# A change to a kernel

A Trainium2 kernel in raw Bass. Each change is traced through the code before it is run; then its result is given, and at the end why.

## The inputs

From the reference program:

~~~python
kernel_name = 'mk_recurrent_d2_jaxref_r8_fd8f37'
~~~

The reference program's inputs, by name, type and shape:

~~~text
L0_attn_x: float32 [4, 512, 512]
L0_attn_wq: float32 [512, 512]
L0_attn_wk: float32 [512, 128]
L0_attn_wv: float32 [512, 128]
L0_attn_wo: float32 [512, 512]
L0_ffn_W_gate: float32 [512, 8]
L0_ffn_b_gate: float32 [8]
L0_ffn_W_e: float32 [8, 512, 512]
L0_ffn_b_e: float32 [8, 512]
L1_attn_Lambda_ri: float32 [64, 2]
L1_attn_p_ri: float32 [64, 2]
L1_attn_q_ri: float32 [64, 2]
L1_attn_Vc_ri: float32 [64, 64, 2]
L1_attn_Ct_ri: float32 [1, 64, 2]
L1_attn_Bp: float32 [64, 1]
L1_attn_D: float32 [1]
L1_attn_log_step: float32 [1]
L1_ffn_weight: float32 [512, 512]
L1_ffn_weight_scale_inv: float32 [4, 4]
L1_ffn_bias: float32 [512]
~~~

## The kernel

This version passes the check below. Parts that the changes do not touch are left out, as marked.

~~~python
from contextlib import ExitStack
import numpy as np
import concourse.bass as bass
from concourse import mybir
from concourse.alu_op_type import AluOpType as ALU
ACT = mybir.ActivationFunctionType
AX = mybir.AxisListType
F32 = mybir.dt.float32
BF16 = mybir.dt.bfloat16
U32 = mybir.dt.uint32
F32R = mybir.dt.float32r
I32 = mybir.dt.int32
P = 128
NB, S, D = 4, 512, 512
KB = D // P
TPB = S // P
NT = NB * TPB
H, HD, KV = 32, 16, 8
R = H // KV
E, TOPK = 8, 2
NS = 64
MT = NT * TOPK + E - 1
# ... lines 23 to 25 left out
VW = 32
KVG = 2 * KV * HD + E
NQK = KB + 1
HALF = R // 2
BLOCKS = [(j, t) for j in range(TPB) for t in range(j, TPB)]
PAIRED = [((0, 0), (0, 1)), ((0, 2), (0, 3)), ((2, 2), (2, 3)), ((1, 1), (3, 3)), ((1, 2), (1, 3))]
ORDER = [0, 2, 3, 1]
# ... lines 33 to 39 stand in the diff
    token_tile = 0
# ... lines 41 to 44 left out
    work, at = {}, 0
    for b in range(NB):
        for h, counts in enumerate(QUARTERS[b]):
# ... lines 48 to 59 left out
    first, last, at = times_of(0), times_of(KB - 1), {}
# ... lines 61 to 104 left out
def due(n):
    return not isinstance(n, int) or n > 0
def nth(b, u):
    return b * (TPB // 2) + u // 2 + 1
# ... lines 109 to 115 left out
    def one(self):
        self.k += 1
        return 1
    def count(self):
        n = self.base + self.k
        assert n > 0
        return n if self.loop is None else (self.loop - self.start) * self.per + n
# ... lines 123 to 132 left out
def build(nc, x_d, wq_d, wk_d, wv_d, wo_d, wg_d, bg_d, we_d, be_d, lam_d, p_d, q_d, vct_d, ct_d, bp_d, dd_d,
          step_d, wft_d, sc_d, bf_d, const_d, dft_d, out_d):
    ctx = ExitStack()
    with ctx:
        def sb(name, shape, dt=F32):
            return ctx.enter_context(nc.sbuf_tensor(name, shape, dt))
        def ps(name, shape, dt=F32):
            return ctx.enter_context(nc.psum_tensor(name, shape, dt))
        def sem(name):
            return ctx.enter_context(nc.semaphore(name))
# ... lines 143 to 147 left out
        qk_d = nc.dram_tensor("turned_parts", [NB, 2, NQK * P, S], F32).ap()
# ... lines 149 to 154 left out
        def const(name):
            return cst[:, COLS[name][0]:COLS[name][1]]
        ident = const("ident")
        ident_b = sb("ident_b", [P, P], BF16)
        tri_b = sb("tri_b", [P, P], BF16)
        ones_b = sb("ones_b", [P, P], BF16)
# ... lines 161 to 166 left out
        wo = wq
        starts["s_tok"] = aligned(nc.sbuf_base)
        s_tok = sb("s_tok", [P, NB, TPB, D])
        kt = sb("kt", [P, 2, 2, S], F32R)
# ... lines 171 to 173 left out
        iota_b = sb("iota_b", [P, P], BF16)
# ... lines 175 to 187 left out
        def take(shape, dt=F32, restart=None):
            if restart is not None:
                used[0] = restart
            n = int(np.prod(shape[1:]))
            words = n if dt in (F32, U32, I32) else (n + 1) // 2
            a = arena[:, used[0]:used[0] + words]
            used[0] += words
            assert used[0] <= NAR, used[0]
            if dt != F32:
                a = a.bitcast(dt)
            names = "abcdef"[:len(shape) - 1]
            if len(shape) > 2:
                a = a.rearrange(f"p ({' '.join(names)}) -> p {' '.join(names)}",
                                **{m: k for m, k in zip(names, shape[1:])})
            return a
        bank = [ps(f"bank{i}", [P, D])[:, :] for i in range(6)]
        bank67 = ps("bank67", [P, 2 * D])
        bank += [bank67[:, 0:D], bank67[:, D:2 * D]]
        qk_turned = bank67[:, 0:NQK * P].rearrange("p (k t) -> p k t", k=NQK)
        def parts(name, shape, space, word):
            return nc.alloc_sbuf_tensor_at(name, shape, F32R, offset=starts[space] + 4 * word)
# ... lines 209 to 216 left out
        a_xt = sems("a_xt", 2)
        a_xl = sems("a_xl", 2)
        a_high, a_low = sem("a_high"), sem("a_low")
        a_q = sems("a_q", 2)
        a_kvg = sems("a_kvg", 2)
        a_rope = sems("a_rope", 2)
        a_add = sems("a_add", 2)
        a_v = sem("a_v")
        a_qt, a_qh, a_ql = sem("a_qt"), sem("a_qh"), sem("a_ql")
        a_ps = sems("a_ps", 2)
# ... lines 227 to 232 stand in the diff
        take([P, 2, KB, P])
        proj_high, proj_low = (parts(name, [P, KB * (D + KVG)], space, word)
# ... lines 235 to 248 left out
        ps_t, ps_q, ps_kvg = bank[0:2], bank[2:4], bank[4:6]
# ... lines 250 to 265 left out
        RB_AT = 10496 + S + TPB * 2 * R * HD
        assert used[0] <= RB_AT - 2 * D
        xl = parts("xl", [P, 2, KB, P], "arena", RB_AT - 2 * D)
        picks = take([P, TOPK, NT, E], restart=RB_AT)
        first, second = picks[:, 0], picks[:, 1]
        take([P, 3, NT, E])
        pos = take([P, NT, E])
        chosen_b = take([P, NT, E], BF16)
        tiles_of, end_a, end_b = (take([P, E]) for _ in range(3))
# ... lines 275 to 281 stand in the diff
        of_place = take([P, TOPK * NT, P], BF16)
        assert used[0] <= 16640, used[0]
        r_chosen = sem("r_chosen")
# ... lines 285 to 293 stand in the diff
            dst = qk_d[b].rearrange("c (k p) t -> p c k t", p=P)[:, :, :, 2 * P * half:2 * P * (half + 1)]
            e.dma_start(dst, qk_parts[:, half].bitcast(F32)).then_inc(a_ps[half], 16)
        def sp_a(e):
# ... lines 297 to 313 left out
            for b in range(NB):
                for u in range(TPB):
                    store_and_load(b, u, b < NB - 1)
                    if u == 0 and b > 1:
# ... lines 318 to 325 stand in the diff
            def prepare(b, u):
# ... lines 327 to 335 left out
                    v.tensor_copy(iota_b[:, :], const("iota")).then_inc(dve_steps, st.one())
# ... lines 337 to 377 left out
            def low(b, u):
# ... lines 379 to 387 stand in the diff
                    e.wait_ge((a_q if name == "q" else a_kvg)[u % 2], nth(b, u))
                    x4 = src[u % 2][:, 0:w].rearrange("p (h d c) -> p h c d", h=heads, c=2)
                    for i, table in enumerate(("cos", "sin")):
# ... lines 391 to 396 stand in the diff
                    e.wait_ge(s4_be, 1)
# ... lines 398 to 400 left out
            def turned_low(b, u):
                e.wait_ge(a_qh, b * TPB + u + 1)
                high, low = (qk_parts[:, u // 2, c, :, (u % 2) * P:(u % 2 + 1) * P] for c in (0, 1))
                v.tensor_tensor(low, qk_turned, high.bitcast(F32), ALU.subtract).then_inc(a_ql, 1)
# ... lines 405 to 407 left out
            def sequence(b, more):
                for u in range(TPB):
                    if u == 3:
                        turned_low(b, 0)
# ... lines 412 to 420 stand in the diff
                        ranks(b - 1, u)
# ... lines 422 to 435 left out
            st.leave(1, NB - 1)
# ... lines 437 to 462 stand in the diff
# ... lines 463 to 594 left out
                g.tensor_tensor(rstd[:, u, :], rstd[:, u, :], const("half"), ALU.pow).then_inc(pool_steps, st.one())
# ... lines 596 to 637 left out
        def load_expert(e, x):
            for n in range(KB):
                e.dma_start(w_e[32 * n:32 * (n + 1), x], we_d[x].rearrange("(i k r) n -> i r k n", i=KB, k=KB)[n]).then_inc(e_load, 16)
        def act_a(e):
# ... lines 642 to 651 left out
            def high_parts(w, parts_of_w):
                for k in range(KB):
                    nc.scalar.copy(parts_of_w[0][:, k, :], w[:, k, :]).then_inc(a_high, 1)
            def lift(b, u):
# ... lines 656 to 662 stand in the diff
            def turned_high(b, u):
                e.wait_ge(a_qt, b * TPB + u + 1)
                if due(at := b * 16):
                    e.wait_ge(a_ps[u // 2], at)
                high = qk_parts[:, u // 2, 0, :, (u % 2) * P:(u % 2 + 1) * P]
                nc.scalar.copy(high, qk_turned).then_inc(a_qh, 1)
# ... lines 669 to 673 left out
            def sequence(b, more):
                for u in range(TPB):
# ... lines 676 to 680 left out
                    behind(b, u, 2, turned_high)
# ... lines 682 to 691 stand in the diff
                    if not due(b) and u == 3:
                        e.wait_ge(s4_load, 128)
                        nc.scalar.activation(inv_step, log_step, ACT.Exp, scale=-1.0).then_inc(s4_step, 1)
# ... lines 695 to 702 left out
            with e.Fori(1, NB - 1) as b:
# ... lines 704 to 716 stand in the diff
            def turn(b, u):
                e.wait_ge(a_xn[u % 2], nth(b, u))
# ... lines 719 to 725 stand in the diff
                if due(at := b * TPB + u):
                    e.wait_ge(a_ql, at)
                for k in range(NQK):
                    i = t.transpose(qk_turned[:, k, :], qk_tok[:, u % 2, k * P:(k + 1) * P], ident)
# ... lines 730 to 740 stand in the diff
                                e.wait_ge(a_low, first_block + k + 1)
                            for x, part in ((xh, 0), (xl, 0), (xh, 1)):
# ... lines 743 to 748 stand in the diff
                            elif due(b):
# ... lines 750 to 756 left out
# ... lines 757 to 777 stand in the diff
                v.tensor_tensor(out, a, b, op).then_inc(dve_steps, st.one())
                e.wait_ge(dve_steps, st.count())
            def total(out, a):
# ... lines 781 to 788 stand in the diff
            lower = compared[:, 0:E * E].rearrange("p (e j) -> p e j", e=E)
# ... lines 790 to 798 left out
# ... lines 799 to 806 stand in the diff
            shape = [P, TOPK * NT, MT]
            v.tensor_tensor(of_tile[:, :, 0, :], slot_q.rearrange("p k n -> p (k n)").unsqueeze(2).to_broadcast(shape),
                            const("i128m")[:, 0:MT].unsqueeze(1).to_broadcast(shape), ALU.is_equal).then_inc(dve_steps, st.one())
# ... lines 810 to 812 left out
# ... lines 813 to 832 stand in the diff
            v.tensor_copy(slots_i.rearrange("p t m -> p (t m)"), quarters).then_inc(r_slot_rows, 1)
        def dve_experts(e, st):
# ... lines 835 to 842 left out
            v.tensor_scalar(eid_f, eid_f, float(E - 1), None, ALU.min).then_inc(dve_steps, st.one())
            e.wait_ge(dve_steps, st.count())
            v.tensor_copy(eid_i[:, :], eid_f[0:1, :]).then_inc(r_eid, 1)
# ... lines 846 to 854 stand in the diff
            t = nc.tensor
# ... lines 856 to 862 stand in the diff
            t = nc.tensor
# ... lines 864 to 870 stand in the diff
        take([P, 2, 2, HALF, S], restart=0)
        pt = take([P, 2, len(BLOCKS), HALF, P], restart=4352)
        vb = take([P, TPB, KV, VW])
        NG = KV
# ... lines 875 to 900 left out
# ... lines 901 to 906 stand in the diff
        b_tm, b_me, b_mr = sem("b_tm"), sem("b_me"), sem("b_mr")
        b_s1, b_m, b_mx = sem("b_s1"), sem("b_m"), sem("b_mx")
        b_s2, b_e, b_sel, b_pv = sem("b_s2"), sem("b_e"), sem("b_sel"), sem("b_pv")
        b_o, b_on, b_o2 = sem("b_o"), sem("b_on"), sem("b_o2")
# ... lines 911 to 913 left out
        NJ = len(BLOCKS)
        ROWS = 3 * HD
        NLD = 2 * 3 * 2
        SELECT_AFTER = [max(n for n in range(NJ) if (j, j) in PAIRED[n // 2]) + 1 for j in range(TPB)]
        VALUES_AFTER = [max(n for n in range(NJ) for t in range(j, TPB) if (j, t) in PAIRED[n // 2]) + 1 for j in range(TPB)]
        VALUES_OF = [max(ORDER.index(j) for j, _ in pair) + 1 for pair in PAIRED]
        S1_BANK = (bank[0], bank[1], bank[5])
        S2_BANK = (bank[2], bank[3], bank[6])
        m_be = sem("m_be")
        def nth_of(per, b, h, k):
# ... lines 924 to 929 stand in the diff
                e.wait_ge(a_ps[half], 16 * (b + 1))
            if due(at := nth_of(NJ, b, h, -2 * NJ)):
                e.wait_ge(b_s2, at)
# ... lines 933 to 941 left out
            q_rows = qk_d[b][:, R * HD * h:R * HD * (h + 2), :].rearrange("c (g s i r) t -> c s i g (r t)", g=2, s=2, r=HALF)
            k_rows = qk_d[b][:, D + HD * h:D + HD * (h + 2), :].rearrange("c (g i) t -> c i g t", g=2)
# ... lines 944 to 950 stand in the diff
            at = 64 * s + ROWS
            e.dma_start(qt[at:at + 2, h // 2 % 2, h % 2].bitcast(F32), m_rows[8 * TPB // 2 * s:8 * TPB // 2 * (s + 1), :]).then_inc(b_mr, 16)
        def pool_b(e, st):
            g = nc.gpsimd
            def values(b):
                if due(at := nth_of(4, b, 0, 0)):
                    e.wait_ge(b_pv, at)
                e.wait_ge(a_v, (b + 1) * TPB)
                alone(e)
                g.tensor_copy(vb[:, :, :, 0:HD], v_tok[:, b].rearrange("p t (h d) -> p t h d", h=KV)).then_inc(b_v, 1)
# ... lines 961 to 966 left out
            def gather(m, of_quarters=range(KB)):
                if m > 1:
                    e.wait_ge(m_xt, m - 1)
                else:
                    for u in range(TPB):
                        e.wait_ge(a_store[u], 16 * NB)
                    e.wait_ge(r_slot_rows, 1)
                alone(e)
                for n in of_quarters:
                    e.indirect_dma_start(xg[m % 2][:, n * P:(n + 1) * P], None, xn_q,
                                         bass.IndirectOffsetOnAxis(ap=slots_i[:, n, m:m + 1], axis=0)).then_inc(m_x[m % 2], 16)
            def bias_parts(parts):
                e.wait_ge(be_load, 48)
                for part in parts:
                    rows = slice(32 * part, 32 * part + E)
                    for cut in range(part + 1):
# ... lines 983 to 986 left out
                        if cut < part:
                            alone(e)
                            g.tensor_tensor(be_f[rows, :], be_f[rows, :], be3[rows, :], ALU.subtract).then_inc(m_be, 1)
                            done[0] += 1
                            e.wait_ge(m_be, done[0])
# ... lines 992 to 1005 stand in the diff
                    for m in before:
                        gather(m + 2, (2, 3))
                    if (b, h) == (NB - 1, NG - 1):
# ... lines 1009 to 1020 stand in the diff
# ... lines 1021 to 1024 left out
        def maxima(e, b, h, n):
            v = nc.vector
            s, kind = first_half(n)
# ... lines 1028 to 1034 stand in the diff
                w = P * (q + 1)
                part = scores_in[:, at:at + w]
                i = v.tensor_tensor_reduce(out=part, in0=part, in1=const("mask")[:, S - w:], scale=1.0, scalar=LOWEST, op0=ALU.add, op1=ALU.max,
                                           accum_out=row_max[:, HALF * s + r, q:q + 1])
                at += w
            i.then_inc(b_m, 1)
        def maxima_parts(e, st, b, h):
            v = nc.vector
            e.wait_ge(b_m, nth_of(NJ, b, h, NJ))
            if due(at := nth_of(1, b, h, 0)):
                e.wait_ge(b_tm, at)
            e.wait_ge(dve_steps, st.count())
            rows = row_max.rearrange("p (s r) t -> p s (r t)", s=2)
            v.tensor_scalar(m_parts[:, :, 0], rows, -1.0, None, ALU.mult).then_inc(dve_steps, st.one())
            e.wait_ge(dve_steps, st.count())
            v.scalar_tensor_tensor(out=m_parts[:, :, 1], in0=rows, scalar=-1.0, in1=m_parts[:, :, 0].bitcast(F32),
                                   op0=ALU.mult, op1=ALU.subtract).then_inc(b_mx, 1)
        def maxima_rows(e, b, h):
            e.wait_ge(b_tm, nth_of(1, b, h, 1))
            if due(at := nth_of(32, b, h, 0)):
                e.wait_ge(b_mr, at)
            nc.vector.tensor_copy(m_rows, S1_BANK[nth_of(NJ, b, h, NJ + 2) % 3][0:2 * 2 * HALF * TPB, 0:P]).then_inc(b_me, 1)
        def dve_b(e, st):
# ... lines 1058 to 1076 left out
            def finish(b, h):
                rows_of(b, h)
                normalise(b, h)
                if h % 2:
                    pair_rows(b, h // 2)
            def expert_x(m):
                e.wait_ge(m_x[m % 2], 16 * KB * (m // 2 + 1))
                if m > 1:
                    e.wait_ge(m_y, m - 1)
# ... lines 1086 to 1092 stand in the diff
                        if following:
# ... lines 1094 to 1110 left out
                    if b == 0 and h in (2, 3):
# ... lines 1112 to 1133 stand in the diff
                    e.wait_ge(m_st[m % 2], 16 * (m // 2))
                a.activation(yo[:, m % 2, :], bank[7], ACT.Relu).then_inc(m_ye, 1)
            def results(b, h, *gaps):
                for kind, n in ended(b, h, *gaps):
                    if kind == "x":
                        expert_y(n)
# ... lines 1140 to 1163 stand in the diff
                    for half in range(2):
                        e.wait_ge(a_ps[half], 16 * NB)
            for u in range(2):
                gate(e, 0, u)
        def scores(e, of_first, g1, of_second, g2):
            for n in range(max(len(of_first), len(of_second))):
                if g1 is not None and n < len(of_first):
                    scores_1(e, *g1, of_first[n])
                if g2 is not None and n < len(of_second):
                    scores_2(e, *g2, of_second[n])
# ... lines 1174 to 1191 stand in the diff
        def scores_2(e, b, h, n):
            t = nc.tensor
# ... lines 1194 to 1204 stand in the diff
            def keys(j):
# ... lines 1206 to 1214 left out
        def turn_maxima(e, b, h):
            t = nc.tensor
# ... lines 1217 to 1239 stand in the diff
                if n > 0:
                    kind, done = UNITS[n - 1]
                    e.wait_ge(m_ye if kind == "x" else b_s, done + 1)
# ... lines 1243 to 1248 stand in the diff
                        expert_of(0)
# ... lines 1250 to 1263 left out
            def quarters(b, h, gap):
                for n, k in WORK[b, h, gap]:
# ... lines 1266 to 1270 left out
                    else:
# ... lines 1272 to 1278 stand in the diff
                    quarters(b, h, 0)
                    scores(e, (5, 6, 7), following, (3, 4, 5), (b, h))
                    quarters(b, h, 1)
# ... lines 1282 to 1288 stand in the diff
                    if following:
                        turn_maxima(e, *following)
# ... lines 1291 to 1297 stand in the diff
            return project
        def sp_b(e):
# ... lines 1300 to 1304 left out
            def go(b):
                for h in range(NG):
# ... lines 1307 to 1313 left out
                    if (b, h) == (NB - 1, 3):
                        e.wait_ge(b_v, NB)
                        for half in range(2):
# ... lines 1317 to 1335 stand in the diff
        c_y = w_e[:, 2:4].rearrange("p e (t k) d -> p (e t) k d", k=TOPK)
# ... lines 1337 to 1417 left out
                g.tensor_tensor(c_rstd[:, u, :], c_mv[:, u, 1:2], const("half"), ALU.pow).then_inc(c_root[u % 2], 1)
# ... lines 1419 to 1669 left out
~~~

## The check

Each version is built for the chip and then run in the instruction-level simulator with its race detector on. The run must end, and the outputs must be finite and agree with the reference within bounds. A version can fail by a data race, a semaphore race, a deadlock, NaN or inf, wrong values, a read of memory that it has not written, or a refusal by the build. The simulator fills memory that was never written with NaN and refuses most reads of bytes that still belong to an earlier tile. The race detector takes semaphore waits and drains, with what follows from them, as order. Queue order serves between TensorE's matmuls and transposes, except in the row-tile case below; on another engine it does not order a compute instruction's write after an earlier compute instruction's read, whatever the distance. It also counts as data races, when nothing orders them, two engines on one PSUM bank and 32-partition quadrant, reads included; two matmuls from different row tiles of one tiling mode into one bank and quadrant; and two Pool instructions in which different Q7 cores both read or both write the same 16 partitions, the cores being counted from each operand's start partition. A wait on an engine's compute instruction covers its earlier compute instructions. Most reads of SBUF or PSUM bytes last written under another tensor's name are refused, padding included.

## Change 1, to the kernel above

~~~diff
--- before.py
+++ after.py
@@ -33,7 +33,8 @@
 GAPS = 5
 PLAN = ("x" * 13 + "oxooxo" + "x" * 7 + "xooxoo" + "x" * 7 + "xooxoo" + "x" * 6)
 SIX, EIGHT = (2, 1, 1, 1, 1), (2, 2, 1, 1, 2)
-SIZES = [(0, 0, 0, 2, 2)] + [SIX, SIX, EIGHT] * 9 + [SIX, EIGHT, (2, 2, 1, 1, 0), (0,) * GAPS]
+NONE = (0,) * GAPS
+SIZES = [NONE, (0, 0, 0, 2, 2)] + [SIX, EIGHT] * 12 + [SIX, SIX] + [SIX, EIGHT, (2, 2, 1, 1, 0), NONE]
 QUARTERS = [SIZES[KV * b:KV * (b + 1)] for b in range(NB)]
 def schedule():
     units, tile = [], 0
@@ -227,6 +228,8 @@
         dve_steps, pool_steps = sem("dve_steps"), sem("pool_steps")
         qk_tok = s_tok.rearrange("p b t d -> p (b t d)")[:, 0:2 * NQK * P].rearrange("p (u n) -> p u n", u=2)
         qk_parts = parts("qk_parts", [P, 2, 2, NQK, 2 * P], "s_tok", 2 * NQK * P)
+        qt_first = parts("qt_first", [P, HALF, S], "s_tok", 2 * NQK * P + 2 * 2 * NQK * 2 * P)
+        assert 2 * NQK * P + 2 * 2 * NQK * 2 * P + HALF * S <= NB * TPB * D
         xin = take([P, TPB, D], restart=0)
         xn = take([P, 2, D])
         xh = parts("xh", [P, 2, KB, P], "arena", used[0])
@@ -275,7 +278,7 @@
         slot_f = take([P, TOPK, NT])
         slot_q = take([P, TOPK, NT])
         slot_r = take([P, TOPK, NT], U32)
-        slot_p = take([P, TOPK, NT], BF16)
+        slot_p = take([P, TOPK, NT])
         eid_f = take([P, MT])
         compared = arena[:, RB_AT + 2 * NT * E:RB_AT + 2 * NT * E + MT * E]
         of_tile = take([P, TOPK * NT, 2, MT], BF16)
@@ -285,9 +288,17 @@
         r_count = sem("r_count")
         r_eid = sem("r_eid")
         r_tile = sem("r_tile")
-        r_place = sem("r_place")
+        r_place, r_place_diff, r_place_high, r_slots = sem("r_place"), sem("r_place_diff"), sem("r_place_high"), sem("r_slots")
         r_back = sem("r_back")
         r_tokens, r_slot_rows = sem("r_tokens"), sem("r_slot_rows")
+        ahead_of, count_of = bank[7][:, P:2 * P], bank[7][:, 2 * P:2 * P + E]
+        of_slot = bank[7][:, 2 * P + E:2 * P + E + 2 * MT]
+        turned_tokens = bank[7][:, 2 * P + E + 2 * MT:2 * P + E + 2 * MT + KB * MT]
+        assert 2 * P + E + 2 * MT + KB * MT <= D
+        ON_DVE = TOPK * NT // 2
+        def turned_x(b, u):
+            return ps_t[0 if isinstance(b, int) and b == NB - 1 else u % 2]
+        AHEAD = ((0, 1, 2), (3, 4, 5), (6, 7, 8), (9,))
         block = ctx.enter_context(nc.Block())
         def store_parts(e, b, half):
             e.wait_ge(a_ql, b * TPB + 2 * half + 2)
@@ -318,8 +329,10 @@
                         store_parts(e, b - 2, 1)
                     if u == 2 and b > 0:
                         store_parts(e, b - 1, 0)
+                    if (b, u) == (NB - 2, TPB - 1):
+                        load_first(e)
+            store_parts(e, NB - 2, 1)
             load_stacks(e, 0, 0)
-            store_parts(e, NB - 2, 1)
         def dve_a(e, st):
             v = nc.vector
             e.wait_ge(a_load, 32)
@@ -379,9 +392,9 @@
                 e.wait_ge(a_xt[u % 2], nth(b, u))
                 if due(at := nth(b, u) - 1):
                     e.wait_ge(a_kvg[u % 2], at)
-                v.tensor_tensor(xl[:, u % 2].rearrange("p k t -> p (k t)"), ps_t[u % 2][:, :],
+                v.tensor_tensor(xl[:, u % 2].rearrange("p k t -> p (k t)"), turned_x(b, u)[:, :],
                                 xh[:, u % 2].rearrange("p k t -> p (k t)").bitcast(F32), ALU.subtract).then_inc(a_xl[u % 2], 1)
-            def rope(b, u):
+            def rope(b, u, between=()):
                 if due(at := 4 * (nth(b, u) - 1)):
                     e.wait_ge(a_add[u % 2], at)
                 for name, w, off, heads, src in (("q", D, 0, H, ps_q), ("k", KV * HD, D, KV, ps_kvg)):
@@ -391,6 +404,9 @@
                         o4 = rt[:, u % 2, i, off:off + w].rearrange("p (h c d) -> p h c d", h=heads, c=2)
                         tab = const(table)[:, u * 8:u * 8 + 8].unsqueeze(1).unsqueeze(1)
                         v.tensor_tensor(o4, x4, tab.to_broadcast([P, heads, 2, 8]), ALU.mult).then_inc(dve_steps, st.one())
+                    if name == "q":
+                        for n in between:
+                            maxima(e, 0, 0, n)
                 if isinstance(b, int) and (b, u) == (0, 3):
                     e.wait_ge(s4_b, 1)
                     v.tensor_copy(right_b[:, 0], bank[5][:, 3 * P:3 * P + 2 * NS].rearrange("p (n c) -> p n c", c=2)).then_inc(s4_be, 1)
@@ -412,9 +428,17 @@
                     elif due(b):
                         turned_low(b - 1, u + 1)
                     ahead(b, u, more, 3, statistics)
+                    first = () if more else AHEAD[u]
+                    for n in first[:1]:
+                        maxima(e, 0, 0, n)
+                    if first == AHEAD[-1]:
+                        maxima_parts(e, st, 0, 0)
+                        maxima_rows(e, 0, 0)
                     ahead(b, u, more, 1, low)
                     ahead(b, u, more, 3, moments)
-                    rope(b, u)
+                    rope(b, u, first[1:2])
+                    for n in first[2:]:
+                        maxima(e, 0, 0, n)
                     if isinstance(b, int):
                         prepare(b, u)
                     if due(b):
@@ -437,26 +461,27 @@
             sequence(NB - 1, False)
             for piece in range(TPB):
                 ranks(NB - 1, piece)
-            for n in range(3):
-                maxima(e, 0, 0, n)
+            for n in (0, 1):
+                maxima(e, 0, 1, n)
             turned_low(NB - 1, 1)
             dve_slots(e, st)
+            turned_low(NB - 1, 2)
             dve_tiles(e, st)
-            turned_low(NB - 1, 2)
             dve_places(e)
-            for n in range(3, 6):
-                maxima(e, 0, 0, n)
+            turned_low(NB - 1, 3)
+            for n in (2, 3):
+                maxima(e, 0, 1, n)
             dve_tokens(e, st)
-            maxima(e, 0, 0, 6)
+            for n in (4, 5):
+                maxima(e, 0, 1, n)
             dve_rows(e, st)
-            turned_low(NB - 1, 3)
-            for n in range(7, NJ):
-                maxima(e, 0, 0, n)
-            maxima_parts(e, st, 0, 0)
+            for n in range(6, NJ):
+                maxima(e, 0, 1, n)
+            maxima_parts(e, st, 0, 1)
+            maxima_rows(e, 0, 1)
             dve_experts(e, st)
-            maxima_rows(e, 0, 0)
             for n in (0, 1):
-                maxima(e, 0, 1, n)
+                maxima(e, 0, 2, n)
             e.wait_ge(r_chosen, NB)
             st.close()
         def act_s4_loads(e):
@@ -656,7 +681,7 @@
                 e.wait_ge(a_tr[u % 2], nth(b, u))
                 if due(at := nth(b, u) - 1):
                     e.wait_ge(a_kvg[u % 2], at)
-                nc.scalar.copy(xh[:, u % 2].rearrange("p k t -> p (k t)"), ps_t[u % 2][:, :]).then_inc(a_xt[u % 2], 1)
+                nc.scalar.copy(xh[:, u % 2].rearrange("p k t -> p (k t)"), turned_x(b, u)[:, :]).then_inc(a_xt[u % 2], 1)
             def value_columns(b, u):
                 e.wait_ge(a_rope[u % 2], nth(b, u))
                 nc.scalar.copy(v_tok[:, b, u, :], ps_kvg[u % 2][:, KV * HD:2 * KV * HD]).then_inc(a_v, 1)
@@ -682,10 +707,12 @@
                     if not due(b) and u == 1:
                         e.wait_ge(a_w, 48)
                         act_s4_loads(e)
-                    if isinstance(b, int) and (u == 3 or (b == NB - 1 and u == 1)):
-                        load_expert(e, b + (1 if b == NB - 1 and u == 3 else 0))
-                    elif u == 3:
-                        x = bass.ds(b, 1)
+                    if not due(b) and u >= 2:
+                        load_expert(e, u - 2)
+                    elif isinstance(b, int) and b == NB - 1 and u % 2:
+                        load_expert(e, NB + u // 2)
+                    elif not isinstance(b, int) and u == 3:
+                        x = bass.ds(b + 1, 1)
                         for n in range(KB):
                             e.dma_start(w_e[32 * n:32 * (n + 1), x], we_d[x].rearrange("x (i k r) n -> i r x k n", i=KB, k=KB)[n])\
                              .then_inc(e_load, 16)
@@ -704,13 +731,19 @@
                 sequence(b, True)
             sequence(NB - 1, False)
             value_columns(NB - 1, TPB - 1)
-            for u in (2, 3):
-                turned_high(NB - 1, u)
-            load_expert(e, NB + 1)
             for par in range(2):
-                e.wait_ge(a_kvg[par], NT // 2)
-            for x in (E - 2, E - 1):
-                load_expert(e, x)
+                e.wait_ge(a_add[par], 4 * NT // 2)
+            e.wait_ge(r_chosen, NB)
+            for n in (0, 1):
+                exps(e, 0, 0, n)
+            turned_high(NB - 1, 2)
+            for n in range(2, 6):
+                exps(e, 0, 0, n)
+            turned_high(NB - 1, 3)
+            act_places(e)
+            for n in range(6, NJ):
+                exps(e, 0, 0, n)
+            maximum_rows(e, 0, 1, 1)
         def pe_a(e):
             t = nc.tensor
             e.wait_ge(a_load, 32)
@@ -719,7 +752,7 @@
                 if due(at := nth(b, u) - 1):
                     e.wait_ge(a_xl[u % 2], at)
                 for k in range(KB):
-                    i = t.transpose(ps_t[u % 2][:, k * P:(k + 1) * P], xn[:, u % 2, k * P:(k + 1) * P], ident)
+                    i = t.transpose(turned_x(b, u)[:, k * P:(k + 1) * P], xn[:, u % 2, k * P:(k + 1) * P], ident)
                 i.then_inc(a_tr[u % 2], 1)
             def turn_qk(b, u):
                 e.wait_ge(a_add[u % 2], 4 * nth(b, u))
@@ -730,11 +763,16 @@
                 i.then_inc(a_qt, 1)
             def sequence(b, more):
                 for u in range(TPB):
+                    if not more:
+                        e.wait_ge(a_xl[u % 2], nth(b, u))
                     if u + 1 < TPB or more:
                         turn(b + (u + 1) // TPB, (u + 1) % TPB)
                     e.wait_ge(a_xl[u % 2], nth(b, u))
                     if due(at := nth(b, u) - 1):
                         e.wait_ge(a_rope[u % 2], at)
+                    first = () if more else AHEAD[u]
+                    for n in first[:1]:
+                        scores_1(e, 0, 0, n)
                     for w, out, n, signal, first_block in ((wq_parts, ps_q, D, a_q, 0), (wkvg_parts, ps_kvg, KVG, a_kvg, KB)):
                         for k in range(KB):
                             if not due(b) and u == 0:
@@ -743,6 +781,10 @@
                                 i = t.matmul(out[u % 2][:, 0:n], x[:, u % 2, k, :], w[part][:, k, :],
                                              start=(k == 0 and x is xh and part == 0), stop=(k == KB - 1 and part == 1))
                         i.then_inc(signal[u % 2], 1)
+                        for n in first[1:2] if signal is a_q else first[2:]:
+                            scores_1(e, 0, 0, n)
+                        if first == AHEAD[-1] and signal is a_q:
+                            turn_maxima(e, 0, 0)
                         if signal is a_q:
                             if u >= 2:
                                 turn_qk(b, u - 2)
@@ -757,21 +799,30 @@
             with e.Fori(1, NB - 1) as b:
                 sequence(b, True)
             sequence(NB - 1, False)
-            scores(e, (0, 1), (0, 0), (), None)
+            scores(e, (0,), (0, 1), (), None)
             for par in range(2):
                 e.wait_ge(a_rope[par], NT // 2)
             e.wait_ge(a_v, NT)
-            scores(e, (2,), (0, 0), (), None)
+            scores(e, (1,), (0, 1), (), None)
             pe_route(e)
+            scores(e, (), None, (0, 1), (0, 0))
             turn_qk(NB - 1, 2)
-            scores(e, (3, 4, 5), (0, 0), (), None)
+            scores(e, (), None, (2, 3, 4, 5), (0, 0))
+            scores(e, (2,), (0, 1), (), None)
             turn_qk(NB - 1, 3)
+            scores(e, (3, 4), (0, 1), (6, 7), (0, 0))
             pe_back(e)
-            scores(e, (6, 7, 8), (0, 0), (), None)
+            scores(e, (5,), (0, 1), (8, 9), (0, 0))
             pe_tokens(e)
-            scores(e, (9,), (0, 0), (), None)
-            turn_maxima(e, 0, 0)
-            scores(e, (0, 1), (0, 1), (), None)
+            scores(e, (6,), (0, 1), (), None)
+            values(e, 0, 0, ORDER[0])
+            scores(e, (7,), (0, 1), (), None)
+            for j in ORDER[1:3]:
+                values(e, 0, 0, j)
+            scores(e, (8, 9), (0, 1), (), None)
+            values(e, 0, 0, ORDER[3])
+            turn_maxima(e, 0, 1)
+            scores(e, (0, 1), (0, 2), (), None)
         def dve_slots(e, st):
             v = nc.vector
             def tt(out, a, b, op):
@@ -781,8 +832,8 @@
                 v.tensor_reduce(out, a, AX.X, ALU.add).then_inc(dve_steps, st.one())
                 e.wait_ge(dve_steps, st.count())
             e.wait_ge(r_count, 1)
-            ahead = bank[2][:, 0:P].rearrange("p (n e) -> p n e", e=E)
-            counts = bank[2][:, P:P + E]
+            ahead = ahead_of.rearrange("p (n e) -> p n e", e=E)
+            counts = count_of
             cmp = compared[:, 0:E * NT].rearrange("p (e i) -> p e i", e=E)
             tt(cmp, counts.unsqueeze(2).to_broadcast([P, E, NT]), const("i128").unsqueeze(1).to_broadcast([P, E, NT]), ALU.is_gt)
             total(tiles_of, cmp)
@@ -799,8 +850,8 @@
             e.wait_ge(dve_steps, st.count())
             v.tensor_scalar(slot_r, slots[:, :, :], P - 1, None, ALU.bitwise_and).then_inc(dve_steps, st.one())
             e.wait_ge(dve_steps, st.count())
-            v.tensor_copy(slot_p, slot_r).then_inc(dve_steps, st.one())
-            e.wait_ge(dve_steps, st.count())
+            v.tensor_copy(slot_p, slot_r).then_inc(r_slots, 1)
+            e.wait_ge(r_slots, 1)
             tt(slot_q, slot_f, slot_p, ALU.subtract)
         def dve_tiles(e, st):
             v = nc.vector
@@ -813,20 +864,28 @@
             e.wait_ge(dve_steps, st.count())
             v.tensor_scalar(of_tile[:, :, 0, :], of_tile[:, :, 0, :], const("part"), None, ALU.mult).then_inc(r_tile, 1)
         def dve_places(e):
-            shape = [P, TOPK * NT, P]
-            nc.vector.tensor_tensor(of_place, slot_p.rearrange("p k n -> p (k n)").unsqueeze(2).to_broadcast(shape),
-                                    iota_b[:, :].unsqueeze(1).to_broadcast(shape), ALU.is_equal).then_inc(r_place, 1)
+            shape = [P, ON_DVE, P]
+            nc.vector.tensor_tensor(of_place[:, 0:ON_DVE], slot_p.rearrange("p k n -> p (k n)")[:, 0:ON_DVE].unsqueeze(2).to_broadcast(shape),
+                                    const("iota").unsqueeze(1).to_broadcast(shape), ALU.is_equal).then_inc(r_place, 1)
+        def act_places(e):
+            a, place_of = nc.scalar, slot_p.rearrange("p k n -> p (k n)")
+            e.wait_ge(r_slots, 1)
+            for n in range(ON_DVE, TOPK * NT):
+                i = a.activation(of_place[:, n], const("iota"), ACT.Abs, bias=place_of[:, n:n + 1], scale=-1.0)
+            i.then_inc(r_place_diff, 1)
+            e.wait_ge(r_place_diff, 1)
+            a.activation(of_place[:, ON_DVE:], of_place[:, ON_DVE:], ACT.Relu, bias=1.0, scale=-1.0).then_inc(r_place_high, 1)
         def dve_tokens(e, st):
             v = nc.vector
             e.wait_ge(r_back, 1)
-            v.tensor_scalar(eid_f, bank[4][:, MT:2 * MT], float(P), None, ALU.mult).then_inc(dve_steps, st.one())
-            e.wait_ge(dve_steps, st.count())
-            v.tensor_tensor(eid_f, eid_f, bank[4][:, 0:MT], ALU.add).then_inc(r_tokens, 1)
+            v.tensor_scalar(eid_f, of_slot[:, MT:2 * MT], float(P), None, ALU.mult).then_inc(dve_steps, st.one())
+            e.wait_ge(dve_steps, st.count())
+            v.tensor_tensor(eid_f, eid_f, of_slot[:, 0:MT], ALU.add).then_inc(r_tokens, 1)
         def dve_rows(e, st):
             v = nc.vector
             e.wait_ge(r_turned, 1)
             quarters = compared[:, 0:KB * MT]
-            v.tensor_scalar(quarters, bank[4][:, P:P + KB * MT], float(KB), None, ALU.mult).then_inc(dve_steps, st.one())
+            v.tensor_scalar(quarters, turned_tokens, float(KB), None, ALU.mult).then_inc(dve_steps, st.one())
             e.wait_ge(dve_steps, st.count())
             v.tensor_scalar(quarters, quarters, const("quarter"), None, ALU.add).then_inc(dve_steps, st.one())
             e.wait_ge(dve_steps, st.count())
@@ -846,9 +905,9 @@
         def pe_route(e):
             t = nc.tensor
             e.wait_ge(r_chosen, NB)
-            t.matmul(bank[2][:, 0:P], tri_b[:, :], chosen_b.rearrange("p t e -> p (t e)"), start=True, stop=False, skip_group_check=True)
+            t.matmul(ahead_of, tri_b[:, :], chosen_b.rearrange("p t e -> p (t e)"), start=True, stop=False, skip_group_check=True)
             for n in range(NT):
-                i = t.matmul(bank[2][:, (n + 1) * E:(NT + 1) * E], ones_b[:, :], chosen_b[:, n].unsqueeze(1).to_broadcast([P, NT - n, E]),
+                i = t.matmul(bank[7][:, P + (n + 1) * E:P + (NT + 1) * E], ones_b[:, :], chosen_b[:, n].unsqueeze(1).to_broadcast([P, NT - n, E]),
                              start=False, stop=(n == NT - 1), skip_group_check=True)
             i.then_inc(r_count, 1)
         def pe_back(e):
@@ -856,7 +915,9 @@
             e.wait_ge(r_tile, 1)
             e.wait_ge(r_place, 1)
             for n in range(TOPK * NT):
-                i = t.matmul(bank[4][:, 0:2 * MT], of_place[:, n, :], of_tile[:, n].rearrange("p c i -> p (c i)"),
+                if n == ON_DVE:
+                    e.wait_ge(r_place_high, 1)
+                i = t.matmul(of_slot, of_place[:, n, :], of_tile[:, n].rearrange("p c i -> p (c i)"),
                              start=(n == 0), stop=(n == TOPK * NT - 1))
             i.then_inc(r_back, 1)
         def pe_tokens(e):
@@ -864,7 +925,7 @@
             e.wait_ge(r_tokens, 1)
             for n in range(KB):
                 for k in range(KB):
-                    i = t.matmul(bank[4][32 * k:32 * (k + 1), P + n * MT:P + (n + 1) * MT], ident[:, 32 * n:32 * (n + 1)],
+                    i = t.matmul(turned_tokens[32 * k:32 * (k + 1), n * MT:(n + 1) * MT], ident[:, 32 * n:32 * (n + 1)],
                                  eid_f, start=True, stop=True, skip_group_check=True)
             i.then_inc(r_turned, 1)
         qt = parts("qt", [P, 2, 2, HALF, S], "arena", 0)
@@ -901,6 +962,7 @@
         hx = take([P, 6, KB, 2])
         w_r, w_i, sq = (take([P, KB]) for _ in range(3))
         b_init = sem("b_init")
+        b_first = sem("b_first")
         b_ld = sems("b_ld", 2)
         b_wo = sem("b_wo")
         b_v = sem("b_v")
@@ -924,6 +986,21 @@
             return b * (NG * per) + (h * per + k)
         def next_group(b, h, n):
             return b + (h + n) // NG, (h + n) % NG
+        def s1_bank(b, h, n):
+            return S1_BANK[1 if (b, h) == (0, 0) else nth_of(NJ, b, h, n) % 3]
+        def s2_bank(b, h, n):
+            return S2_BANK[n % 2 if (b, h) == (0, 0) else nth_of(NJ, b, h, n) % 3]
+        def load_first(e):
+            e.wait_ge(b_init, 4)
+            for half in range(2):
+                e.wait_ge(a_ps[half], 16)
+            q_rows = qk_d[0][:, 0:R * HD, :].rearrange("c (s i r) t -> c s i (r t)", s=2, r=HALF)
+            k_rows = qk_d[0][:, D:D + 2 * HD, :].rearrange("c (g i) t -> c i g t", g=2)
+            for s in range(2):
+                for piece, (of_q, of_k) in enumerate(((0, 0), (0, 1), (1, 0))):
+                    at = 64 * s + HD * piece
+                    e.dma_start(kt[at:at + HD, 0].bitcast(F32), k_rows[of_k]).then_inc(b_first, 16)
+                    e.dma_start(qt_first[at:at + HD].bitcast(F32).rearrange("i r t -> i (r t)"), q_rows[of_q, s]).then_inc(b_first, 16)
         def load_stacks(e, b, h):
             e.wait_ge(b_init, 4)
             for half in range(2):
@@ -944,7 +1021,8 @@
             for s in range(2):
                 for piece, (of_q, of_k) in enumerate(((0, 0), (0, 1), (1, 0))):
                     at = 64 * s + HD * piece
-                    e.dma_start(kt[at:at + HD, buf].bitcast(F32), k_rows[of_k]).then_inc(b_ld[buf], 16)
+                    if (b, h) != (0, 0):
+                        e.dma_start(kt[at:at + HD, buf].bitcast(F32), k_rows[of_k]).then_inc(b_ld[buf], 16)
                     e.dma_start(qt[at:at + HD, buf].bitcast(F32).rearrange("i g r t -> i g (r t)"), q_rows[of_q, s]).then_inc(b_ld[buf], 16)
         def maximum_rows(e, b, h, s):
             e.wait_ge(b_me, nth_of(1, b, h, 1))
@@ -992,14 +1070,12 @@
             done = [0]
             def go(b):
                 for h in range(NG):
-                    if h == 0:
+                    if h == 0 and b > 0:
                         values(b)
                     select(b, h, 0)
                     if (b, h) == (NB - 1, NG - 1):
                         rows(e, 0, 0)
                     before = [m for m in TURNS.get((*next_group(b, h, -1), 1), ()) if m + 2 < MT]
-                    if (b, h) == (0, 0):
-                        gather(1, (2, 3))
                     for m in before:
                         gather(m + 2, (0, 1))
                     select(b, h, 2)
@@ -1009,12 +1085,14 @@
                         rows(e, 0, 1)
                     select(b, h, 3)
                     select(b, h, 1)
+                    if (b, h) == (0, 0):
+                        gather(0)
+                        gather(1)
                     for m in TURNS.get((b, h, 0), ()):
                         if m + 2 < MT:
                             gather(m + 2)
+            values(0)
             bias_parts((0, 1, 2))
-            gather(0)
-            gather(1, (0, 1))
             for b in range(NB):
                 go(b)
             st.close()
@@ -1028,7 +1106,7 @@
             if n == 0 and due(at := nth_of(1, b, h, 0)):
                 e.wait_ge(b_mx, at)
             e.wait_ge(b_s1, nth_of(NJ, b, h, n + 1))
-            scores_in = S1_BANK[nth_of(NJ, b, h, n) % 3]
+            scores_in = s1_bank(b, h, n)
             at, heads = 0, (0, 1) if kind == 4 else (kind % 2,) * 2
             queries = QUERIES_OF[kind]
             for r, q in zip(heads, queries):
@@ -1086,7 +1164,7 @@
                 v.transpose(xgt[:, m % 2].rearrange("p (c t r) -> p t c r", t=KB, c=KB), xg[m % 2].rearrange("p (t c k) -> p t c k", t=KB, c=KB))\
                     .then_inc(m_xt, 1)
             def go(b):
-                for h in range(NG):
+                for h in range(1 if b == 0 else 0, NG):
                     following = next_group(b, h, 1) if b * NG + h + 1 < NB * NG else None
                     after = next_group(b, h, 2) if b * NG + h + 2 < NB * NG else None
                     for n in range(2, 8):
@@ -1112,22 +1190,23 @@
                         numerators(e, st, h - 2)
                     for m in TURNS.get((b, h, 1), ()):
                         expert_x(m)
+            finish(0, 0)
             for b in range(NB):
                 go(b)
             st.close()
         def projected(e, b, u, from_bank=7):
             e.wait_ge(b_p, b * TPB + (u + 1))
             nc.scalar.copy(s_tok[:, b, u, :], bank[from_bank]).then_inc(b_s, 1)
+        def exps(e, b, h, n):
+            s, i = n % 2, n // 2
+            e.wait_ge(b_s2, nth_of(NJ, b, h, n + 1))
+            if due(at := nth_of(4, b, h, VALUES_OF[i] - 4)):
+                e.wait_ge(b_pv, at)
+            first, second = (BLOCKS.index(block) for block in PAIRED[i])
+            nc.scalar.activation(pt[:, s, first:second + 1:second - first].rearrange("p c r q -> p c (r q)"),
+                         s2_bank(b, h, n).rearrange("p (c x) -> p c x", c=2), ACT.Exp, scale=HD ** -0.5).then_inc(b_e, 1)
         def act_b(e):
             a = nc.scalar
-            def exps(b, h, n):
-                s, i = n % 2, n // 2
-                e.wait_ge(b_s2, nth_of(NJ, b, h, n + 1))
-                if due(at := nth_of(4, b, h, VALUES_OF[i] - 4)):
-                    e.wait_ge(b_pv, at)
-                first, second = (BLOCKS.index(block) for block in PAIRED[i])
-                a.activation(pt[:, s, first:second + 1:second - first].rearrange("p c r q -> p c (r q)"),
-                             S2_BANK[nth_of(NJ, b, h, n) % 3].rearrange("p (c x) -> p c x", c=2), ACT.Exp, scale=HD ** -0.5).then_inc(b_e, 1)
             def expert_y(m):
                 e.wait_ge(m_y, m + 1)
                 if m > 1:
@@ -1140,24 +1219,21 @@
                     else:
                         projected(e, n // TPB, n % TPB)
             def go(b):
-                for h in range(NG):
+                for h in range(1 if b == 0 else 0, NG):
                     for n in (0, 1, 2):
-                        exps(b, h, n)
+                        exps(e, b, h, n)
                     results(b, h, 0)
                     for n in (3, 4, 5):
-                        exps(b, h, n)
+                        exps(e, b, h, n)
                     results(b, h, 1)
                     for n in (6, 7):
-                        exps(b, h, n)
+                        exps(e, b, h, n)
                     results(b, h, 2)
                     if b * NG + h + 1 < NB * NG:
                         maximum_rows(e, *next_group(b, h, 1), 1)
                     for n in (8, 9):
-                        exps(b, h, n)
+                        exps(e, b, h, n)
                     results(b, h, 3, 4)
-            for par in range(2):
-                e.wait_ge(a_add[par], 4 * NT // 2)
-            e.wait_ge(r_chosen, NB)
             for b in range(NB):
                 go(b)
                 if b == 0:
@@ -1174,18 +1250,25 @@
         def scores_1(e, b, h, n):
             t = nc.tensor
             s, kind = first_half(n)
-            if n == 0:
-                e.wait_ge(b_ld[h // 2 % 2], b * (2 * 16 * NLD) + 16 * NLD * (h // 4 + 1))
+            alone_in_bank = (b, h) == (0, 0)
+            if n == 0 and alone_in_bank:
+                e.wait_ge(b_first, 16 * NLD)
+            elif n == 0:
+                buf = h // 2 % 2
+                e.wait_ge(b_ld[buf], b * (2 * 16 * NLD) + 16 * NLD * (h // 4 + 1) - (16 * NLD // 2 if buf == 0 else 0))
             if n == 2 and due(at := nth_of(1, b, h, 0)):
                 e.wait_ge(b_me, at)
-            if due(at := nth_of(NJ, b, h, n - 2)):
+            if (b, h) == (0, 1) and n == 0:
+                e.wait_ge(b_m, NJ)
+            elif due(at := nth_of(NJ, b, h, n if alone_in_bank else n - 2)):
                 e.wait_ge(b_m, at)
+            stack = qt_first if alone_in_bank else qt[:, h // 2 % 2, h % 2]
             rows = slice(64 * s, 64 * s + ROWS)
             r, queries = None if kind == 4 else kind % 2, QUERIES_OF[kind]
             at = 0
             for x, q in enumerate(queries):
                 w = P * (q + 1)
-                i = t.matmul(S1_BANK[nth_of(NJ, b, h, n) % 3][:, at:at + w], qt[rows, h // 2 % 2, h % 2, x if r is None else r, q * P:w],
+                i = t.matmul(s1_bank(b, h, n)[:, at:at + w], stack[rows, x if r is None else r, q * P:w],
                              kt[rows, h // 2 % 2, h % 2, 0:w], start=(x == 0), stop=True, skip_group_check=True)
                 at += w
             i.then_inc(b_s1, 1)
@@ -1194,11 +1277,12 @@
             s, i = n % 2, n // 2
             if n == 0:
                 e.wait_ge(b_mr, nth_of(32, b, h, 32))
-            if n == 2 and not due(nth_of(1, b, h, 0)):
+            if (b, h) == (0, 1) and n == 0:
                 e.wait_ge(a_ql, NT)
-            if due(at := nth_of(NJ, b, h, n - 2)):
+                e.wait_ge(b_e, NJ)
+            elif due(at := nth_of(NJ, b, h, n - (1 if (b, h) == (0, 0) else 2))):
                 e.wait_ge(b_e, at)
-            to = S2_BANK[nth_of(NJ, b, h, n) % 3]
+            to = s2_bank(b, h, n)
             rows = slice(64 * s, 64 * s + ROWS + 2)
             pair = PAIRED[i]
             queries = qt[rows, h // 2 % 2, h % 2].rearrange("p r (t q) -> p t r q", q=P)
@@ -1217,23 +1301,21 @@
             e.wait_ge(b_mx, nth_of(1, b, h, 1))
             t.transpose(S1_BANK[nth_of(NJ, b, h, NJ + 2) % 3][0:2 * 2 * HALF * TPB, 0:P], m_parts.rearrange("p s c x -> p (s c x)").bitcast(F32), ident)\
                 .then_inc(b_tm, 1)
+        def values(e, b, h, j):
+            if j == 0:
+                if due(at := nth_of(1, b, h, 0)):
+                    e.wait_ge(b_o, at)
+                if h == 0:
+                    e.wait_ge(b_v, b + 1)
+            e.wait_ge(b_e, nth_of(NJ, b, h, VALUES_AFTER[j]))
+            e.wait_ge(b_sel, nth_of(4, b, h, ORDER.index(j) + 1))
+            at = BLOCKS.index((j, j))
+            for r in range(R):
+                i = nc.tensor.matmul(bank[4][VW * r:VW * (r + 1), j * P:], vb[:, j, h, :], pt[:, r // HALF, at:at + TPB - j, r % HALF, :],
+                             start=(j == ORDER[0]), stop=(j == ORDER[-1]), skip_group_check=True)
+            i.then_inc(b_pv, 1)
         def pe_b(e):
             t = nc.tensor
-            def values(b, h, j):
-                if j == 0:
-                    if (b, h) == (0, 0):
-                        e.wait_ge(r_slot_rows, 1)
-                    if due(at := nth_of(1, b, h, 0)):
-                        e.wait_ge(b_o, at)
-                    if h == 0:
-                        e.wait_ge(b_v, b + 1)
-                e.wait_ge(b_e, nth_of(NJ, b, h, VALUES_AFTER[j]))
-                e.wait_ge(b_sel, nth_of(4, b, h, ORDER.index(j) + 1))
-                at = BLOCKS.index((j, j))
-                for r in range(R):
-                    i = t.matmul(bank[4][VW * r:VW * (r + 1), j * P:], vb[:, j, h, :], pt[:, r // HALF, at:at + TPB - j, r % HALF, :],
-                                 start=(j == ORDER[0]), stop=(j == ORDER[-1]), skip_group_check=True)
-                i.then_inc(b_pv, 1)
             def expert_of(tile):
                 ex[tile] = e.value_load(eid_i[0:1, tile:tile + 1], min_val=0, max_val=E - 1)
             def bank_free(n):
@@ -1243,6 +1325,7 @@
             def expert(m, k):
                 if k == 0:
                     if m == 0:
+                        e.wait_ge(r_slot_rows, 1)
                         e.wait_ge(r_eid, 1)
                         e.wait_ge(e_load, 16 * KB * E)
                         e.wait_ge(m_be, 9)
@@ -1272,7 +1355,7 @@
                         project(at // TPB, at % TPB, k)
             ex = {}
             def go(b):
-                for h in range(NG):
+                for h in range(1 if b == 0 else 0, NG):
                     following = next_group(b, h, 1) if b * NG + h + 1 < NB * NG else None
                     after = next_group(b, h, 2) if b * NG + h + 2 < NB * NG else None
                     scores(e, (2, 3, 4), following, (0, 1, 2), (b, h))
@@ -1282,7 +1365,7 @@
                     if (b, h) == (NB - 1, NG - 1):
                         pe_taps(e, 0)
                     scores(e, (8, 9), following, (6, 7), (b, h))
-                    values(b, h, 0)
+                    values(e, b, h, 0)
                     quarters(b, h, 2)
                     if (b, h) == (NB - 1, NG - 1):
                         pe_taps(e, 1)
@@ -1291,7 +1374,7 @@
                     scores(e, (0, 1), after, (8, 9), (b, h))
                     quarters(b, h, 3)
                     for j in ORDER[1:]:
-                        values(b, h, j)
+                        values(e, b, h, j)
                     quarters(b, h, 4)
             for b in range(NB):
                 go(b)
@@ -1317,19 +1400,19 @@
                             e.wait_ge(a_ps[half], 16 * NB)
                         for c in range(2):
                             e.dma_start(dft[c], dft_d[c].rearrange("(k p) n -> p k n", p=P)).then_inc(c_dft, 16)
-                    if not due(b) and h == 0:
-                        for half in range(2):
-                            store_parts(e, NB - 1, half)
-                        for par in range(2):
-                            e.wait_ge(a_kvg[par], NT // 2)
-                        for r in range(R):
-                            for g in range(2):
-                                at = VW * r + HD * g
-                                e.dma_start(wo[at:at + HD], wo_d.rearrange("(k g r d) n -> g r d k n", g=2, r=R, d=HD)[g, r])\
-                                 .then_inc(b_wo, 16)
             for s in range(2):
                 maximum_rows(e, 0, 0, s)
+            for par in range(2):
+                e.wait_ge(a_kvg[par], NT // 2)
+            for x in (E - 2, E - 1):
+                load_expert(e, x)
             load_stacks(e, 0, 2)
+            for half in range(2):
+                store_parts(e, NB - 1, half)
+            for r in range(R):
+                for g in range(2):
+                    at = VW * r + HD * g
+                    e.dma_start(wo[at:at + HD], wo_d.rearrange("(k g r d) n -> g r d k n", g=2, r=R, d=HD)[g, r]).then_inc(b_wo, 16)
             for b in range(NB):
                 go(b)
         w_lin, c_x, c_g_o = w_e[:, 0], w_e[:, 1], w_e[:, 7]
~~~

### Trace

1. Hunks in order.
- SIZES/NONE: moves the work plan; group (0,0) gets no quarters.
- qt_first: new F32R tensor inside s_tok words.
- slot_p becomes F32.
- New semaphores; `ahead_of`, `count_of`, `of_slot` and `turned_tokens` become columns of bank[7]; turned_x; AHEAD.
- sp_a: load_first at (2,3); load_stacks after the last store.
- dve_a: low through turned_x; maxima(0,0) inside the last sequence; tail reordered, with turned_low(3,1..3) between the routing parts.
- act_a: expert loads moved; exps(0,0), turned_high(3,2), (3,3) and act_places at the tail.
- pe_a: turned_x, scores_1(0,0) among the projections, new tail.
- dve_slots/places/tokens/rows, pe_route/back/tokens: new banks and split of of_place.
- load_first, load_stacks without kt for (0,0), b_ld counts, s1_bank/s2_bank.
- pool_b: values(0) first, gathers later.
- exps and values lifted out; go starts at h=1 for b=0.
- sp_b: loads reordered.

2. Work plan. The sizes number 1 + 1 + 24 + 2 + 4 = 32 = NB*KV, so QUARTERS slices are whole. Closed by the count; the unseen part of schedule() is left alone.

3. Space. In s_tok: 1280 + 5120 + 1024 = 7424 words, at most 8192. Arena from RB_AT = 10496 + 512 + 512 = 11520: picks 256, unnamed 384, pos 128, chosen_b 64, 24, four slot arrays 128, eid_f 39, of_tile 1248 give 13791; of_place 2048 gives 15839, under 16640. Bank 7: 256 + 8 + 78 + 156 = 498, at most 512. All fit.

4. Does scores_1(0,0) read written bytes? load_first issues 2*3*2 = 12 DMAs, so b_first reaches 192 = 16*NLD, which `e.wait_ge(b_first, 16 * NLD)` asks. The rows are 64s..64s+47, and three pieces of 16 cover them. Its `a_ps[half] >= 16` cannot be filled by the next store: store (1,0) waits a_ql >= 6, turned_low follows turned_high, and turned_high(1,0) waits a_ps[0] >= 16. The b_init increments are left out.

5. b_ld counts. load_stacks(0,0) now gives 6*16 = 96 on b_ld[0]; scores_1(0,1,0) waits 192 - 96 = 96. For h=4: 384 - 96 = 288 = 96 + 192. For b=1, h=0: 384 + 192 - 96 = 480 = 96 + 192 + 192. These agree. scores_2(0,0,0) comes after scores_1(0,1,0) on PE, so its qt is covered too.

6. Bank 0 and bank 1 in the last sequence. turned_x(3,u) is always bank 0. PE waits `a_xl[u % 2] >= nth(b, u)` before turning (3,u+1), so low(3,u) has read. scores_1(0,0) uses bank 1, last read by low(2,3), which PE waited for before projecting (2,3). Each next n waits b_m >= n. The turn_maxima(0,0) bank is S1_BANK[12 % 3] = bank 0, after low(3,3). No conflict here.

7. Does the maxima chain lock? At u=3 PE does scores_1 n=9, the q matmuls, then turn_maxima waiting b_mx. DVE does turned_low(3,0), maxima 9, maxima_parts, then waits b_tm. turned_low(3,0) needs turn_qk(3,0), issued at u=2. Each waits only on earlier work of the other, so no cycle appears.

8. Bank 7. `qk_turned = bank67[:, 0:NQK * P]` spans 640 columns, so its k=4 slice is bank[7][:, 0:128], on all 128 partitions. The routing results now start at bank[7] column 128. Both uses therefore lie in one bank and all four quadrants. Before the change routing used banks 2 and 4. Are the two uses ordered?

9. First pair: turned_low(3,1) on DVE against pe_route on PE. The PE tail is scores_1(0,1,0), the a_rope and a_v waits, scores_1(0,1,1), pe_route. pe_route waits only `e.wait_ge(r_chosen, NB)` and then writes `ahead_of`. scores_1(0,1,0) waits b_m >= 10 and n=1 waits b_m >= 9.

The DVE tail is ranks(3, ·), maxima(0,1,0), maxima(0,1,1), `turned_low(NB - 1, 1)`, dve_slots. maxima(0,1,1) waits b_s1 for scores_1(0,1,1), the last PE work before pe_route. So turned_low(3,1), reading qk_turned in banks 6 and 7, starts only after that signal, while PE goes straight on to write bank 7. PE waits for no a_ql of 14 there. The increments of r_chosen are not printed, but the DVE ranks it would follow stand ahead of these maxima, and nothing printed ties it to turned_low(3,1). This pair is unordered.

10. Second pair, independent of r_chosen: dve_slots against turn_qk(3,2). dve_slots waits r_count, then reads `count_of` in its first compare and rearranges `ahead_of` for later use. On PE, after pe_route, come scores_2(0,0,0) and (0,0,1), which wait b_mr >= 32 and no b_e (n - 1 is -1 and 0, not due). Then turn_qk(3,2) waits a_add and `a_ql >= 3*4+2 = 14`.

Count 14 is turned_low(3,1), which is *before* dve_slots on DVE. So PE writes bank 7 columns 0..127 by transposes with nothing waiting for dve_slots' reads of columns 256..263. The r_slots signal is awaited only by DVE itself and act_places, and act_places comes after turned_high(3,3).

11. Third pair: turned_high(3,2) on ACT waits a_qt and reads qk_turned, bank 7 included. It too is not ordered with dve_slots' reads. The check counts reads of one bank and quadrant by two engines. The Trainium skill's PSUM page says the same of the chip: guard by bank and quadrant rather than by address, since disjoint columns still collide.

12. Remaining places. act_places: |iota - slot|, then Relu(1 - x), gives the one-hot; slot_p is F32 and iota F32, and the bias is a [P,1] pointer. r_place_high is awaited at n == ON_DVE. (0,1) scores_2 on bank 6 waits a_ql >= 16. scores_1(0,1,1) uses S1_BANK[11 % 3] = bank 5, after the a_rope and a_v waits. These hold.

13. Weighing. No refusal by the build or deadlock was found. Moving routing into bank 7 drops the separation from qk_turned, and the waits kept (r_chosen, a_ql >= 14) name events ahead of the conflicting reads. The disjoint columns mean values might come out right, but the detector counts the bank. The forecast is a data race on PSUM bank 7, met around pe_route and turn_qk(3,2).

Verdict before the run: it fails with a data race (chance of passing: 6 in 100).

### Result

The version failed with a data race.

~~~text
PsumBankConflict: PSUM bank conflict (core 0): DVE READ(bank67) and the earlier PE WRITE(bank67) both use PSUM bank 7, partitions 0-31, and nothing orders them: the earlier instruction is PE instruction #555 and engine DVE is only synchronized with PE instructions through #538.
Prior Instruction I-7141 :  PE Matmult out=[dt.float32@bank67_set+768:[[1024, 128], [1, 8]]] in=[dt.bfloat16@arena_set+24696:[[36880, 128], [1, 8]], dt.bfloat16@ones_b_set:[[128, 128], [1, 128]]] start_tensor_calc=False stop_tensor_calc=True tile_size=(128, 128) tile_position=(0, 0)  update:S[r_count]++1
Current Instruction I-1168 : DVE TensorTensor wait:S[a_qh]>=14 out=[dt.float32r@qk_parts_49_set+1408:[[5120, 128], [256, 5], [1, 128]]] in=[dt.float32@bank67_set:[[1024, 128], [1, 640]], dt.float32@qk_parts_49_set+128:[[5120, 128], [256, 5], [1, 128]]] op=AluOpType.subtract  update:S[a_ql]++1
~~~

## Trying a fix

Step 9 found this: PE #555, a `pe_route` matmul at `bank67` word 768, meets `turned_low(NB - 1, 1)`, where DVE knows PE only through #538. Bank 4 also separates steps 10 and 11's pairs; `values(0, 0, 0)` must then wait for `r_slot_rows`.

~~~diff
--- before.py
+++ after.py
@@ -292,7 +292,7 @@
         r_back = sem("r_back")
         r_tokens, r_slot_rows = sem("r_tokens"), sem("r_slot_rows")
-        ahead_of, count_of = bank[7][:, P:2 * P], bank[7][:, 2 * P:2 * P + E]
-        of_slot = bank[7][:, 2 * P + E:2 * P + E + 2 * MT]
-        turned_tokens = bank[7][:, 2 * P + E + 2 * MT:2 * P + E + 2 * MT + KB * MT]
+        ahead_of, count_of = bank[4][:, P:2 * P], bank[4][:, 2 * P:2 * P + E]
+        of_slot = bank[4][:, 2 * P + E:2 * P + E + 2 * MT]
+        turned_tokens = bank[4][:, 2 * P + E + 2 * MT:2 * P + E + 2 * MT + KB * MT]
         assert 2 * P + E + 2 * MT + KB * MT <= D
         ON_DVE = TOPK * NT // 2
@@ -908,5 +908,5 @@
             t.matmul(ahead_of, tri_b[:, :], chosen_b.rearrange("p t e -> p (t e)"), start=True, stop=False, skip_group_check=True)
             for n in range(NT):
-                i = t.matmul(bank[7][:, P + (n + 1) * E:P + (NT + 1) * E], ones_b[:, :], chosen_b[:, n].unsqueeze(1).to_broadcast([P, NT - n, E]),
+                i = t.matmul(bank[4][:, P + (n + 1) * E:P + (NT + 1) * E], ones_b[:, :], chosen_b[:, n].unsqueeze(1).to_broadcast([P, NT - n, E]),
                              start=False, stop=(n == NT - 1), skip_group_check=True)
             i.then_inc(r_count, 1)
@@ -1304,4 +1304,6 @@
         def values(e, b, h, j):
             if j == 0:
+                if (b, h) == (0, 0):
+                    e.wait_ge(r_slot_rows, 1)
                 if due(at := nth_of(1, b, h, 0)):
                     e.wait_ge(b_o, at)
~~~

Bank 4 held `ps_kvg[0]`, whose readers PE awaits through `a_rope`, `a_v` and `r_chosen` before `pe_route`. It is next written by `pe_back`, after `r_tile`, and by `values`, now after `r_slot_rows`. That wait cannot lock: `dve_rows` needs maxima only through (0, 1, 5), whose scores precede `pe_tokens`. The columns still end at 498. The main risk is a second fault in the many moved pieces, such as reused arena words in left-out lines. Chance of passing: 77 in 100.

The patched version passed the check.

The run confirms that the patched version passes the check; it was not run on a chip. The patch cures the fault by moving the routing results from bank 7 to bank 4. It gives up that placing, and `values(0, 0, 0)` cannot start before `dve_rows` ends. The forecast's list of writers omits `pe_tokens`, which also writes bank 4, after `r_tokens`. That `a_rope` and `r_chosen` cover bank 4's readers rests on left-out lines.

## Why change 1 failed

PSUM accesses by two engines need an order per bank and quadrant, whatever their columns. Before the change, routing in banks 2 and 4 kept clear of `qk_turned` in banks 6 and 7, and `values` waited for `r_slot_rows` before it overwrote bank 4.

A chip would be harmed if the accesses overlap in time: the PSUM page reports an error and mostly wrong data for the colliding reader, even at disjoint columns.

The trace in hindsight. The forecast was right. Step 9 decided it: "turned_low(3,1), reading qk_turned in banks 6 and 7, starts only after that signal, while PE goes straight on to write bank 7".

Step 9 left open the unprinted increments of `r_chosen`; the result settles that they do not order this pair. Steps 10 and 11 name further pairs (`dve_slots` reading bank 7 against `turn_qk(3,2)` and `turned_high(3,2)`). The failing run did not reach a verdict on them, as the first pair ended the check; the patched version has neither, since `dve_slots` reads bank 4 there. Step 4 leaves the `b_init` increments and step 2 part of `schedule()` to unseen lines.

To carry over. When results move into free columns of a PSUM bank, list every other tensor view that reaches that bank, such as a two-bank view, and find for each cross-engine pair the wait that orders it, because disjoint columns in one bank and quadrant still conflict.
